# A change to a kernel

A Trainium2 kernel in Tile for eight cores. Each change is traced through the code before it is run; then its result is given, and at the end why.

## The inputs

From the reference program:

~~~python
kernel_name = 'mk_adaln_ffn_d2_seqx_r4_4645cf'
~~~

The reference program's inputs, by name, type and shape, before any split over the cores:

~~~text
x: bfloat16 [16, 256, 256]
cond_1024: bfloat16 [16, 256]
L0_cond_weight_matrix: bfloat16 [512, 256]
L0_cond_W_proj: bfloat16 [256, 256]
L0_cond_b_proj: bfloat16 [256]
L0_ffn_w_gate: bfloat16 [768, 256]
L0_ffn_w_up: bfloat16 [768, 256]
L0_ffn_w_down: bfloat16 [256, 768]
L1_cond_W_z: bfloat16 [256, 256]
L1_cond_U_z: bfloat16 [256, 256]
L1_cond_C_z: bfloat16 [256, 256]
L1_cond_b_z: bfloat16 [256]
L1_cond_W_r: bfloat16 [256, 256]
L1_cond_U_r: bfloat16 [256, 256]
L1_cond_C_r: bfloat16 [256, 256]
L1_cond_b_r: bfloat16 [256]
L1_cond_W: bfloat16 [256, 256]
L1_cond_U: bfloat16 [256, 256]
L1_cond_C: bfloat16 [256, 256]
L1_cond_b: bfloat16 [256]
L1_ffn_gate_w: bfloat16 [256, 8]
L1_ffn_c_fc: bfloat16 [8, 256, 1024]
L1_ffn_fc_bias: bfloat16 [8, 1, 1024]
L1_ffn_c_proj: bfloat16 [8, 1024, 256]
L1_ffn_proj_bias: bfloat16 [8, 1, 256]
~~~

## The kernel

This version passes the check below. Parts that the changes do not touch are left out, as marked.

~~~python
import numpy as np
from concourse import mybir, bass_isa
import concourse.bass as bass
from concourse.masks import make_identity, make_upper_triangular
F32 = mybir.dt.float32
BF = mybir.dt.bfloat16
I16 = mybir.dt.int16
U16 = mybir.dt.uint16
U32 = mybir.dt.uint32
I32 = mybir.dt.int32
A = mybir.AluOpType
AF = mybir.ActivationFunctionType
X = mybir.AxisListType.X
ALL = [list(range(8))]
N_SCAN = 6
TOL = 2.0 ** -6
def input_shard_spec():
    ax = ("core_a", "core_b", "hbm")
    return {
        "x": (ax, None, None),
        "cond_1024": (ax, None),
        "L0_ffn_w_gate": (ax, None),
        "L0_ffn_w_up": (ax, None),
        "L0_ffn_w_down": (ax, None),
    }
def kernel(tc, ins, outs):
    nc = tc.nc
    V, S, G, T, SY = nc.vector, nc.scalar, nc.gpsimd, nc.tensor, nc.sync
    out = outs[0]
    def allgather(*pairs):
        dsts, srcs = pairs[0::2], pairs[1::2]
        with tc.collective(replica_groups=ALL, shared_outs=list(dsts), sems=len(dsts)) as cc:
            incs = [cc.remote_dma_broadcast_einops(d, c, remote_sem=s, repeat="R p f -> S p R f") for d, c, s in zip(dsts, srcs, cc.sems)]
            for d, n, s in zip(dsts, incs, cc.sems):
                cc.wait_inc(s, n, acquire=[d])
    with tc.sbuf_pool(name="const", bufs=1) as cp, tc.psum_pool(name="banks", bufs=1) as pp:
        def bank(i, dt=F32):
            return pp.tile([128, 512 if dt == F32 else 1024], dt, name="bank%d" % i, tag="b%d" % i, bufs=1)
        turn = {}
        def ring(ids, dt=F32):
            turn[ids] = turn.get(ids, -1) + 1
            return bank(ids[turn[ids] % len(ids)], dt)
        GU, TR = (0, 1, 2, 3), (4, 5)
        warm = cp.tile([128, 1], F32, name="warm")
        V.memset(warm[:], 0.0)
        S.activation(warm[:], warm[:], AF.Erf)
        xin = cp.tile([128, 4, 256], BF, name="xin")
        SY.dma_start(out=xin[:], in_=ins["x"][:, :, :].rearrange("b (h p) d -> p (b h) d", p=128))
        wproj = cp.tile([128, 2, 256], BF, name="wproj")
        S.dma_start(out=wproj[:], in_=ins["L0_cond_W_proj"][:, :].rearrange("(k p) c -> p k c", p=128))
        cond = cp.tile([2, 256], BF, name="cond")
        SY.dma_start(out=cond[:], in_=ins["cond_1024"][:, :])
        wcond = cp.tile([128, 4, 256], BF, name="wcond")
        S.dma_start(out=wcond[:], in_=ins["L0_cond_weight_matrix"][:, :].rearrange("(k p) c -> p k c", p=128))
        brow = cp.tile([1, 4, 256], BF, name="brow")
        SY.dma_start(out=brow[:, 0, :], in_=ins["L0_cond_b_proj"][:].unsqueeze(0))
        wgu = cp.tile([96, 2, 256], BF, name="wgu")
        SY.dma_start(out=wgu[:, 0, :], in_=ins["L0_ffn_w_gate"][:, :])
        SY.dma_start(out=wgu[:, 1, :], in_=ins["L0_ffn_w_up"][:, :])
        for i, n in enumerate(("L1_cond_b_z", "L1_cond_b_r", "L1_cond_b")):
            SY.dma_start(out=brow[:, 1 + i, :], in_=ins[n][:].unsqueeze(0))
        wdn = cp.tile([96, 256], BF, name="wdn")
        SY.dma_start(out=wdn[:], in_=ins["L0_ffn_w_down"][:, :].rearrange("h (t c) -> (h t) c", t=3))
        cw = cp.tile([128, 3, 2, 256], BF, name="cw")
        xw = cp.tile([128, 3, 2, 256], BF, name="xw")
        uw = cp.tile([128, 3, 2, 256], BF, name="uw")
# ... lines 67 to 69 left out
        gwb = cp.tile([128, 2, 8], BF, name="gwb")
        SY.dma_start(out=gwb[:], in_=ins["L1_ffn_gate_w"][:, :].rearrange("(k p) c -> p k c", p=128))
        fbrow = cp.tile([64, 128], BF, name="fbrow")
        SY.dma_start(out=fbrow[:], in_=ins["L1_ffn_fc_bias"][:, :, :].rearrange("e o (h p) -> (e o h) p", p=128))
        pbrow = cp.tile([8, 256], BF, name="pbrow")
        SY.dma_start(out=pbrow[:], in_=ins["L1_ffn_proj_bias"][:, :, :].rearrange("e o d -> (e o) d"))
        ltab = nc.inline_tensor(np.tril(np.ones((8, 8), np.float32), -1), name="rank_lt")
        lt = cp.tile([128, 8], F32, name="lt")
        pid = SY.partition_id()
        SY.dma_start(out=lt[:], in_=ltab[bass.ds(pid, 1), :].partition_broadcast(128))
        ident = cp.tile([128, 128], BF, name="ident")
        make_identity(nc, ident[:])
        identf = cp.tile([128, 128], F32, name="identf")
        make_identity(nc, identf[:])
        euler = cp.tile([128, 4], F32, name="euler")
        V.memset(euler[:], float(np.e))
        triu = cp.tile([128, 128], BF, name="triu")
        make_upper_triangular(nc, triu[:], val=1.0, diag=False)
        ones = cp.tile([128, 128], BF, name="ones")
        V.memset(ones[:], 1.0)
        iota8 = cp.tile([128, 8], F32, name="iota8")
        G.iota(iota8[:], [[1, 8]], base=0, channel_multiplier=0, allow_small_or_imprecise_dtypes=True)
        iota120 = cp.tile([128, 120], BF, name="iota120")
        G.iota(iota120[:], [[1, 120]], base=0, channel_multiplier=0, allow_small_or_imprecise_dtypes=True)
        iota16 = cp.tile([128, 128], BF, name="iota16")
        G.iota(iota16[:], [[0, 8], [1, 16]], base=0, channel_multiplier=0, allow_small_or_imprecise_dtypes=True)
        tokv = cp.tile([128, 2], F32, name="tokv")
        G.iota(tokv[:], [[128, 2]], base=0, channel_multiplier=1, allow_small_or_imprecise_dtypes=True)
        thr = cp.tile([128, 8, 4], F32, name="thr")
        G.iota(thr[:].rearrange("p e j -> p (e j)"), [[0, 8], [128, 4]], base=0, channel_multiplier=0, allow_small_or_imprecise_dtypes=True)
        iota15 = cp.tile([1, 15, 8], F32, name="iota15")
        G.iota(iota15[:].rearrange("p b e -> p (b e)"), [[1, 15], [0, 8]], base=0, channel_multiplier=0, allow_small_or_imprecise_dtypes=True)
        p16 = np.arange(128)
        wraps = nc.inline_tensor(np.concatenate([p16[:, None] % 16 == p16[None] % 16, p16[:, None] // 16 == np.arange(8)[None]], 1).astype(np.float32), name="wraps")
        wrapf = cp.tile([128, 136], F32, name="wrapf")
        SY.dma_start(out=wrapf[:], in_=wraps[:, :])
        def after(op, first):
            tc.add_manual_dep(op.ins, first.ins.name, mybir.DependencyInfo(mybir.DependencyClass.Sync, mybir.DependencyReason.DATA), reason="keep the engine free for the critical path")
        def global_max(m, k, nm, also=()):
            ev = cp.tile([128, 8, k], F32, name=nm + "_e")
            allgather(ev[:], m, *also)
            lm = cp.tile([128, k], F32, name=nm + "_l")
            V.tensor_reduce(lm[:], ev[:].rearrange("p r f -> p f r"), X, A.max)
            tp = bank(7)
            T.transpose(tp[0:k, 0:128], lm[:], identf[:])
            cm = cp.tile([k, 1], F32, name=nm + "_c")
            V.tensor_reduce(cm[:], tp[0:k, 0:128], X, A.max)
            T.transpose(tp[:, 128 : 128 + k], cm[:].broadcast_to([k, 128]), identf[0:k, 0:k])
            return tp[:, 128 : 128 + k]
        def scales(g, k, nm):
            s = cp.tile([128, k], F32, name=nm + "_s")
            V.tensor_scalar(s[:], g, 1.0 / 32767.0, 1e-12, A.mult, A.max)
            r = cp.tile([128, k], F32, name=nm + "_r")
            V.reciprocal(r[:], s[:])
            return s, r
        def dequant(w, P, nb, nm, first=None, second=None):
            w3 = w.rearrange("p (n b) -> p n b", b=32)
            am = cp.tile([P, nb], F32, name=nm + "am")
# ... lines 128 to 131 left out
            rs = cp.tile([P, nb], F32, name=nm + "rs")
            V.reciprocal(rs[:], am[:])
            q = cp.tile([P, nb, 32], F32, name=nm + "q", tag="dq_q")
# ... lines 135 to 137 left out
            qi = cp.tile([P, nb, 32], I16, name=nm + "qi", tag="dq_qi")
            V.tensor_scalar(qi[:], q[:], 7.0, -8.0, A.min, A.max)
            qb = cp.tile([P, nb, 32], BF, name=nm + "qb", tag="dq_qb")
            V.tensor_tensor(qb[:], qi[:], am[:].unsqueeze(2).broadcast_to([P, nb, 32]), A.mult)
            return qb[:].rearrange("p n b -> p (n b)")
        Ob = cp.tile([128, 6, 512], BF, name="Ob")
        x1T = cp.tile([128, 2, 512], BF, name="x1T")
        with tc.sbuf_pool(name="l0", bufs=1) as lp:
# ... lines 146 to 149 left out
            xT = lp.tile([128, 2, 512], BF, name="xT")
# ... lines 151 to 157 left out
            condT = cp.tile([128, 2, 2], BF, name="condT")
            S.activation(condT[:].rearrange("p k b -> p (k b)"), sm[:, 0:4], AF.Copy)
            bias = cp.tile([128, 2], F32, name="bias")
# ... lines 161 to 164 left out
            u0 = cp.tile([128, 2, 2], F32, name="u0")
            for c in range(2):
                S.activation(u0[:, c, :], sm[:, 16 + 2 * c : 18 + 2 * c], AF.Identity, bias=bias[:, c : c + 1])
            ue = cp.tile([128, 2, 2], F32, name="ue")
            S.activation(ue[:], u0[:], AF.Erf, scale=float(1.0 / np.sqrt(2.0)))
            ue2 = cp.tile([128, 2, 2], F32, name="ue2")
            G.tensor_scalar(ue2[:], ue[:], 1.0, 0.5, A.add, A.mult)
            uT = cp.tile([128, 2, 2], BF, name="uT")
# ... lines 173 to 176 left out
            uW = cp.tile([128, 2, 2], F32, name="uW")
# ... lines 178 to 186 left out
            lgs = lp.tile([128, 2, 2, 256], F32, name="lgs")
# ... lines 188 to 196 left out
            send1 = lp.tile([128, 384], BF, name="send1")
            V.tensor_copy(send1[:].rearrange("p (i g) -> p g i", g=4), tps)
            gath1 = lp.tile([128, 8, 384], BF, name="gath1")
            lgf = lgs[:].rearrange("p c b t -> p (c b t)")
            mx2 = cp.tile([128, 2], F32, name="mx2")
            for c in range(2):
                V.tensor_reduce(mx2[:, c : c + 1], lgs[:, c].rearrange("p b t -> p (b t)"), X, A.max, apply_absolute_value=True)
            mx = cp.tile([128, 1], F32, name="mx")
# ... lines 205 to 207 left out
            xi = lp.tile([128, 2, 512], I16, name="xi")
            xq = lp.tile([128, 2, 512], BF, name="xq")
# ... lines 210 to 213 left out
            for s_ in range(4):
                d = {}
                for sfx, dt in (("b", BF), ("f", F32)):
                    d["Z" + sfx] = cp.tile([128, 2, 130], dt, name="Z%s%d" % (sfx, s_))
                    G.memset(d["Z" + sfx][:], 1.0)
                    d["HH" + sfx] = cp.tile([128, 2, 130], dt, name="HH%s%d" % (sfx, s_))
# ... lines 220 to 222 left out
            Gs = lp.tile([128, 6, 512], F32, name="Gs")
            Us = lp.tile([128, 6, 512], F32, name="Us")
            mgu = cp.tile([128, 2, 6], F32, name="mgu")
# ... lines 226 to 233 left out
            mgu2 = cp.tile([128, 2], F32, name="mgu2")
# ... lines 235 to 237 left out
            condP = cp.tile([128, 2, 34], BF, name="condP")
            G.memset(condP[:], 0.0)
            sel = cp.tile([1, 34], BF, name="sel")
# ... lines 241 to 244 left out
            vhl = cp.tile([34, 3, 256], BF, name="vhl")
            vf = cp.tile([34, 3, 256], F32, name="vf")
            vhi = cp.tile([34, 3, 256], BF, name="vhi")
# ... lines 248 to 257 left out
            bsel = cp.tile([34, 2, 256], BF, name="bsel")
# ... lines 259 to 261 left out
            uwn = cp.tile([128, 2, 2, 256], BF, name="uwn")
# ... lines 263 to 267 left out
            fb = cp.tile([128, 64], F32, name="fb")
            S.activation(fb[:], fbp, AF.Copy)
            G16 = lp.tile([128, 6, 512], I16, name="G16")
            U16t = lp.tile([128, 6, 512], I16, name="U16t")
            sig = lp.tile([128, 6, 512], F32, name="sig")
            S16 = lp.tile([128, 6, 512], U16, name="S16", tag="s16")
            P = Gs
            mp = cp.tile([128, 7], F32, name="mp")
# ... lines 276 to 290 left out
            mp2 = cp.tile([128, 1], F32, name="mp2")
            V.tensor_reduce(mp2[:], mp[:], X, A.max)
            k1 = cp.tile([128, 1], F32, name="k1")
            V.tensor_scalar(k1[:], sgu[:, 0:1], 1.0 / 65536.0, None, A.mult)
            mp3 = cp.tile([128, 1], F32, name="mp3")
# ... lines 296 to 298 left out
            k2 = cp.tile([128, 1], F32, name="k2")
# ... lines 300 to 304 left out
            send2 = lp.tile([128, 192], BF, name="send2")
            for c in range(2):
                S.activation(send2[:].rearrange("p (h t c) -> p c h t", t=3, c=2)[:, c], tpd[:, c, :].rearrange("p (h t) -> p h t", t=3), AF.Copy)
            gath2 = cp.tile([128, 8, 192], BF, name="gath2")
# ... lines 309 to 326 left out
            GS16 = lp.tile([128, 6, 512], I16, name="GS16", tag="s16")
            O = sig
            mo = cp.tile([128, 6], F32, name="mo")
# ... lines 330 to 336 left out
            mo2 = cp.tile([128, 1], F32, name="mo2")
            V.tensor_reduce(mo2[:], mo[:], X, A.max)
            k3 = cp.tile([128, 1], F32, name="k3")
            V.tensor_tensor(k3[:], sgs[:], sgu[:, 1:2], A.mult)
            mo3 = cp.tile([128, 1], F32, name="mo3")
# ... lines 342 to 344 left out
            k4 = cp.tile([128, 1], F32, name="k4")
            V.tensor_tensor(k4[:], k3[:], ro[:], A.mult)
            O16 = G16
            for m in range(6):
# ... lines 349 to 351 left out
                elif m in (1, 4):
                    G.tensor_scalar(Ob[:, m], O16[:, m], so[:], 0.0, A.mult, A.add)
                else:
                    V.tensor_scalar(Ob[:, m], O16[:, m], so[:], None, A.mult)
            dps = [bank(6), bank(7)]
            for m in range(6):
                for c in range(2):
                    T.matmul(dps[c][:], g2v[:, c * 128 : (c + 1) * 128, m], Ob[:, m], start=m == 0, stop=m == 5)
            for c in range(2):
                V.tensor_tensor(x1T[:, c, :], dps[c][:], xT[:, c, :], A.add)
        ew = cp.tile([128, 8, 4096], BF, name="ew")
        for e in range(8):
            d1 = SY.dma_start(out=ew[:, e, 0:2048].rearrange("p (k h) -> p k h", k=2), in_=ins["L1_ffn_c_fc"][e].rearrange("(k p) h -> p k h", p=128))
            d2 = SY.dma_start(out=ew[:, e, 2048:4096].rearrange("p (k d) -> p k d", k=8), in_=ins["L1_ffn_c_proj"][e].rearrange("(k p) d -> p k d", p=128))
            for d in (d1, d2):
                after(d, late)
        g2v = gath2[:].rearrange("p r (h m) -> p (r h) m", m=6)
        acc = cp.tile([128, 4, 256], F32, name="acc")
        hT2 = cp.tile([128, 512, 2], BF, name="hT2")
        hTb = hT2[:].rearrange("p t k -> p k t")
        hlo = cp.tile([128, 2, 512], BF, name="hlo")
        hf = [cp.tile([128, 2, 130], F32, name="hf%d" % s_) for s_ in range(4)]
        with tc.sbuf_pool(name="gru", bufs=1) as gp_:
            for s_ in range(4):
                st[s_].update(gate_acc[s_], xh=gp_.tile([128, 2, 128], F32, name="xh%d" % s_))
            dmax = gp_.tile([128, 4], F32, name="dmax")
            def wsl(w, g, k, c):
                return w[:, g, k, c * 128 : (c + 1) * 128]
            def inputs_of(s_, g, ps):
                for k in range(2):
                    for c in range(2):
                        T.matmul(ps[:, c, :], wsl(xw, g, k, c), x1T[:, k, s_ * 128 : s_ * 128 + 128], start=False, stop=False, skip_group_check=True)
            def add(w, g, ps, mv):
                for k in range(2):
                    for c in range(2):
                        T.matmul(ps[:, c, :], wsl(w, g, k, c), mv[:, k, 0:128], start=False, stop=True, skip_group_check=True)
            def flat(t):
                return t[:].rearrange("p c t -> p (c t)")
            def recur(s_, Z, HH, dt, hn, before, ph):
                av = gp_.tile([128, 260], F32, name="av%d" % s_, tag="av%d" % s_, bufs=2)
                G.tensor_scalar(av[:], flat(Z), -1.0, 1.0, A.mult, A.add)
                S.activation(HH[:, :, 1:129], ph, AF.Tanh)
                if s_ % 2:
                    G.tensor_copy(HH[:, :, 0:1], before[:, :, 128:129])
                cv = gp_.tile([128, 260], dt, name="cv%d" % s_, tag="cv%d%s" % (s_, "f" if dt == F32 else "b"), bufs=2)
                V.tensor_tensor(cv[:], flat(Z), flat(HH), A.mult)
                V.tensor_tensor_scan(flat(hn), av[:], cv[:], 0.0, A.mult, A.add)
# ... lines 399 to 401 left out
            for it in range(N_SCAN):
                last = it == N_SCAN - 1
                sfx, dt = ("f", F32) if last else ("b", BF)
                for s_ in (0, 2, 1, 3):
                    d = st[s_]
                    hb = hprev[s_]
                    Z, HH = d["Z" + sfx], d["HH" + sfx]
# ... lines 409 to 412 left out
                    else:
                        add(uw, 1, d["pr"], hb)
                        r = gp_.tile([128, 2, 128], BF, name="r%d" % s_, tag="r%d" % s_, bufs=2)
                        S.activation(r[:], d["pr"], AF.Sigmoid)
                        rh = gp_.tile([128, 2, 128], BF, name="rh%d" % s_, tag="rh%d" % s_, bufs=2)
# ... lines 418 to 421 left out
                    hn = hf[s_] if last else gp_.tile([128, 2, 130], BF, name="hn%d" % s_, tag="hn%d" % s_, bufs=2)
# ... lines 423 to 427 left out
                    elif not last:
                        add(uwn, 0, d["pr"], hb)
                        S.activation(d["ph"], d["xh"][:], AF.Copy)
                        dn = gp_.tile([128, 2, 130], BF, name="dn%d" % s_, tag="dn%d" % s_, bufs=2)
# ... lines 432 to 436 left out
                    if last and s_ == 0:
                        over = gp_.tile([128, 4], BF, name="over")
                        V.tensor_scalar(over[:], dmax[:], TOL, None, A.is_gt)
                        T.matmul(misc[0:1, 64:68], ones[:, 0:1], over[:], start=True, stop=True)
                        flag = gp_.tile([1, 1], I32, name="flag")
                        V.tensor_reduce(flag[:], misc[0:1, 64:68], X, A.max)
            pos = (0, 2, 1, 3)
            def split(t):
                c = slice(pos[t] * 128, pos[t] * 128 + 128)
                if t % 2 == 0:
                    S.activation(hTb[:, :, c], hf[t][:, :, 1:129], AF.Copy)
                    G.tensor_tensor(hlo[:, :, c], hf[t][:, :, 1:129], hTb[:, :, c], A.subtract)
                else:
                    V.tensor_copy(hTb[:, :, c], hf[t][:, :, 1:129])
                    V.tensor_tensor(hlo[:, :, c], hf[t][:, :, 1:129], hTb[:, :, c], A.subtract)
# ... lines 452 to 454 left out
            with tc.If(go_on > 0, preferred_fallthrough_block=False):
                with tc.For_i(0, 256):
                    for b in range(2):
                        hq = gp_.tile([128, 2, 256], BF, name="hq")
                        rq = gp_.tile([128, 2, 256], BF, name="rq")
                        for h in range(2):
                            V.tensor_copy(hq[:, :, h * 128 : (h + 1) * 128], hf[2 * b + h][:, :, 0:128])
                        def full(g, mv):
                            ps = bank(7)[:].rearrange("p (c t) -> p c t", c=2)
                            for c in range(2):
                                T.matmul(ps[:, c, :], vhl[:, g, c * 128 : (c + 1) * 128], bsel[:, b, :], start=c == 0, stop=False, skip_group_check=True)
                                for k in range(2):
                                    T.matmul(ps[:, c, :], wsl(xw, g, k, c), x1T[:, k, b * 256 : b * 256 + 256], start=False, stop=False, skip_group_check=True)
                                for k in range(2):
                                    T.matmul(ps[:, c, :], wsl(uw, g, k, c), mv[:, k, :], start=False, stop=k == 1, skip_group_check=True)
                            return ps
# ... lines 471 to 481 left out
        with tc.sbuf_pool(name="rt", bufs=1) as rp:
            lgt = rp.tile([128, 4, 8], F32, name="lgt")
            m8 = rp.tile([128, 4, 8], F32, name="m8")
            i8 = rp.tile([128, 4, 8], U32, name="i8")
            i8f = rp.tile([128, 4, 2], F32, name="i8f")
            oh = rp.tile([128, 4, 2, 8], BF, name="oh")
            dl = rp.tile([128, 4], F32, name="dl")
            pr = rp.tile([128, 4, 2], F32, name="pr")
            cnt = rp.tile([128, 16], F32, name="cnt")
# ... lines 491 to 511 left out
            NB = 15
            cnt_op = V.tensor_copy(cnt[:], tot)
            c8 = rp.tile([128, 8], F32, name="c8")
            V.tensor_tensor(c8[:], cnt[:, 0:8], cnt[:, 8:16], A.add)
            nbc = rp.tile([128, 8, 4], F32, name="nbc")
            V.tensor_tensor(nbc[:], c8[:].unsqueeze(2).broadcast_to([128, 8, 4]), thr[:], A.is_gt)
            nb = rp.tile([128, 8], F32, name="nb")
            V.tensor_reduce(nb[:], nbc[:], X, A.add)
            last_b = rp.tile([128, 8], F32, name="last_b")
            V.tensor_tensor_scan(last_b[:], ones[:, 0:8], nb[:], 0.0, A.mult, A.add)
            base = rp.tile([128, 8], F32, name="base")
            V.tensor_tensor(base[:], last_b[:], nb[:], A.subtract)
            ranks = rp.tile([128, 4, 16], F32, name="ranks")
            V.tensor_copy(ranks[:], rank)
            posf = rp.tile([128, 4, 2, 8], F32, name="posf")
            lr = rp.tile([128, 4, 8], F32, name="lr")
            V.tensor_tensor(lr[:], ranks[:, :, 0:8], ranks[:, :, 8:16], A.add)
            V.scalar_tensor_tensor(lr[:], base[:].unsqueeze(1).broadcast_to([128, 4, 8]), 128.0, lr[:], A.mult, A.add)
            V.tensor_tensor(posf[:], oh[:], lr[:].unsqueeze(2).broadcast_to([128, 4, 2, 8]), A.mult)
            sp = rp.tile([128, 8], F32, name="sp")
            V.tensor_reduce(sp[:], posf[:].rearrange("p t k e -> p (t k) e"), X, A.add)
            hi_i = rp.tile([128, 8], I16, name="hi_i")
            V.tensor_scalar(hi_i[:], sp[:], 1.0 / 16.0, 0.46875, A.mult, A.subtract)
            hi_f = rp.tile([128, 8], F32, name="hi_f")
            V.tensor_copy(hi_f[:], hi_i[:])
            lo_f = rp.tile([128, 8], F32, name="lo_f")
            V.scalar_tensor_tensor(lo_f[:], hi_f[:], -16.0, sp[:], A.mult, A.add)
            LO = rp.tile([128, 8, 128], BF, name="LO")
            HI = rp.tile([128, 8, 120], BF, name="HI")
            HI2 = rp.tile([128, 4, 120], BF, name="HI2")
            inv = bank(6)[:, 0:120]
            todo = [(t, k) for t in (0, 2, 1, 3) for k in range(2)]
            n_mm = 0
            for t, k in todo:
                j = 2 * t + k
                V.tensor_scalar(LO[:, j, :], iota16[:], lo_f[:, j : j + 1], None, A.is_equal)
                V.tensor_scalar(HI[:, j, :], iota120[:], hi_f[:, j : j + 1], tokv[:, pos[t] % 2 : pos[t] % 2 + 1], A.is_equal, A.mult)
                T.matmul(inv, LO[:, j, :], HI[:, j, :], start=n_mm == 0, stop=False)
                n_mm += 1
                if pos[t] >= 2:
                    q = (t // 2) * 2 + k
                    V.tensor_scalar(HI2[:, q, :], iota120[:], hi_f[:, j : j + 1], 256.0, A.is_equal, A.mult)
                    T.matmul(inv, LO[:, j, :], HI2[:, q, :], start=False, stop=(t, k) == todo[-1])
            slot_tok = rp.tile([128, 120], U16, name="slot_tok")
            V.tensor_scalar(slot_tok[:], inv, 2.0, None, A.mult)
            ebc = rp.tile([1, NB, 8], F32, name="ebc")
            V.tensor_tensor(ebc[:], last_b[0:1, :].unsqueeze(1).broadcast_to([1, NB, 8]), iota15[:], A.is_le)
            ebf = rp.tile([1, NB], F32, name="ebf")
            V.tensor_reduce(ebf[:], ebc[:], X, A.add)
            ebi = rp.tile([1, 16], I32, name="ebi")
            V.tensor_scalar(ebi[:, 0:NB], ebf[:], 7.0, None, A.min)
            xs = rp.tile([128, NB * 128, 2], BF, name="xs")
            ys = rp.tile([128, NB * 128, 2], BF, name="ys")
            s0 = 0
            for n in (192, 384, 384, 384, 384, 192):
                G.indirect_copy(xs[:, s0 : s0 + n, :], hT2[:], slot_tok[:, s0 // 16 : (s0 + n) // 16], i_know_this_is_slow=True)
                s0 += n
            def prep(b):
                e = V.value_load(ebi[0:1, b : b + 1], min_val=0, max_val=7)
                wf = rp.tile([128, 2, 1024], BF, name="wf", tag="wf", bufs=2)
                V.tensor_copy(wf[:].rearrange("p k h -> p (k h)"), ew[:, bass.ds(e, 1), 0:2048].rearrange("p a f -> p (a f)"))
                bf_ = rp.tile([128, 8], F32, name="bf_", tag="bf_", bufs=3)
                V.tensor_copy(bf_[:], fb[:, bass.ds(e * 8, 8)])
                wp = rp.tile([128, 8, 256], BF, name="wp", tag="wp", bufs=2)
                V.tensor_copy(wp[:].rearrange("p k h -> p (k h)"), ew[:, bass.ds(e, 1), 2048:4096].rearrange("p a f -> p (a f)"))
                return wf, bf_, wp
            def fc_stage(b, w):
                g = rp.tile([128, 8, 128], BF, name="g", tag="g", bufs=3)
                for q in range(2):
                    ps = ring((0, 1, 2, 3))[:].rearrange("p (h t) -> p h t", h=4)
                    for h4 in range(4):
                        h = 4 * q + h4
                        for k in range(2):
                            T.matmul(ps[:, h4, :], w[0][:, k, h * 128 : (h + 1) * 128], xs[:, b * 128 : (b + 1) * 128, k], start=k == 0, stop=k == 1)
                        S.activation(g[:, h, :], ps[:, h4, :], AF.Gelu, bias=w[1][:, h : h + 1])
                return g
            def proj_stage(b, w, g):
                ps = ring((4, 5))[:, 0:256].rearrange("p (c t) -> p c t", c=2)
                for c in range(2):
                    for h in range(8):
                        T.matmul(ps[:, c, :], w[2][:, h, c * 128 : (c + 1) * 128], g[:, h, :], start=h == 0, stop=h == 7)
                S.activation(ys[:, b * 128 : (b + 1) * 128, :].rearrange("p t c -> p c t"), ps, AF.Copy)
            ws = {0: prep(0), 1: prep(1)}
            gs = {0: fc_stage(0, ws[0])}
            def step(b):
                if b + 2 < NB:
                    ws[b + 2] = prep(b + 2)
                if b + 1 < NB:
                    gs[b + 1] = fc_stage(b + 1, ws[b + 1])
                proj_stage(b, ws[b], gs[b])
            for b in range(3):
                step(b)
            G.tensor_tensor(dl[:], m8[:, :, 1], m8[:, :, 0], A.subtract)
            ed = rp.tile([128, 4], F32, name="ed")
            G.tensor_tensor(ed[:], euler[:], dl[:], A.pow)
            G.tensor_scalar(dl[:], ed[:], 1.0, 0.0, A.add, A.add)
            V.reciprocal(pr[:, :, 0], dl[:])
            V.tensor_tensor(pr[:, :, 1], pr[:, :, 0], ed[:], A.mult)
            cev = rp.tile([128, 8, 16], F32, name="cev")
            allgather(cev[:], cnt[:])
            wrap = rp.tile([128, 136], BF, name="wrap")
            G.tensor_copy(wrap[:], wrapf[:])
            wrap16 = rp.tile([128, 128], BF, name="wrap16")
            G.tensor_scalar(wrap16[:], wrapf[:, 0:128], 16.0, 0.0, A.mult, A.add)
            wr = rp.tile([128, 2, 8, 8], BF, name="wr")
            for i, f in enumerate((hi_f, lo_f)):
                G.tensor_tensor(wr[:, i], f[:].unsqueeze(2).broadcast_to([128, 8, 8]), wrapf[:, 128:136].unsqueeze(1).broadcast_to([128, 8, 8]), A.mult)
            for b in range(3, 6):
                step(b)
            lo = rp.tile([128, 8, 16], F32, name="lo")
            G.tensor_tensor(lo[:], cev[:], lt[:].unsqueeze(2).broadcast_to([128, 8, 16]), A.mult)
            off = rp.tile([128, 16], F32, name="off")
            V.tensor_reduce(off[:], lo[:].rearrange("p r f -> p f r"), X, A.add)
            t1 = rp.tile([128, 8], F32, name="t1")
            V.tensor_reduce(t1[:], cev[:, :, 0:8].rearrange("p r f -> p f r"), X, A.add)
            V.tensor_tensor(off[:, 8:16], off[:, 8:16], t1[:], A.add)
            V.tensor_tensor(ranks[:], ranks[:], off[:].unsqueeze(1).broadcast_to([128, 4, 16]), A.add)
            keep = rp.tile([128, 4, 16], F32, name="keep")
            V.tensor_scalar(keep[:], ranks[:], 1279.5, None, A.is_lt)
            V.tensor_tensor(keep[:], keep[:], oh3, A.mult)
            keep4 = keep[:].rearrange("p t (k e) -> p t k e", k=2)
            for k in range(2):
                V.tensor_tensor(keep4[:, :, k, :], keep4[:, :, k, :], pr[:, :, k : k + 1].broadcast_to([128, 4, 8]), A.mult)
            wk = rp.tile([128, 4, 2], F32, name="wk")
            V.tensor_reduce(wk[:], keep4, X, A.add)
            wtb = rp.tile([128, 4, 8], BF, name="wtb")
            V.tensor_tensor(wtb[:], keep4[:, :, 0, :], keep4[:, :, 1, :], A.add)
            tok_slot = rp.tile([128, 66], U16, name="tok_slot")
            G.memset(tok_slot[:], 0)
            for b in range(6, 9):
                step(b)
            wps = bank(6)[:, 0:64]
            T.matmul(wps, wrap16[:], wr[:, 0].rearrange("p j c -> p (j c)"), start=True, stop=False)
            T.matmul(wps, wrap[:, 0:128], wr[:, 1].rearrange("p j c -> p (j c)"), start=False, stop=True)
            V.tensor_scalar(tok_slot[:, 0:64], wps, 2.0, None, A.mult)
            wtp = bank(7, BF)[0:8, 0:512]
            for t in range(4):
                T.transpose(wtp[:, t * 128 : (t + 1) * 128], wtb[:, t, :], ident[:])
            wT = rp.tile([8, 512], BF, name="wT")
            V.tensor_copy(wT[:], wtp)
            for b in range(9, 12):
                step(b)
            for t in range(4):
                ps = ring((6, 7))[:, 0:256]
                for k in range(2):
                    T.matmul(ps[:, k * 128 : (k + 1) * 128], x1T[:, k, t * 128 : (t + 1) * 128], ident[:], start=k == 0, stop=False, skip_group_check=True)
                T.matmul(ps, wT[:, t * 128 : (t + 1) * 128], pbrow[:], start=False, stop=True, skip_group_check=True)
                V.tensor_copy(acc[:, t, :], ps)
            for b in range(12, NB):
                step(b)
            ob = [rp.tile([128, 256], BF, name="ob%d" % t) for t in range(4)]
            gg = [rp.tile([128, 258, 2], BF, name="gg%d" % t) for t in range(4)]
            for t in range(4):
                G.indirect_copy(gg[t][:], ys[:], tok_slot[:, 16 * t : 16 * t + 17], i_know_this_is_slow=True)
            for t in range(4):
                ps = ring((6, 7))[:].rearrange("p (k d) -> p k d", k=2)
                for k in range(2):
                    for c in range(2):
                        T.matmul(ps[:, k, c * 128 : (c + 1) * 128], gg[t][:, k * 128 : (k + 1) * 128, c], ident[:], start=k == 0 and c == 0, stop=True, skip_group_check=True)
                V.scalar_tensor_tensor(acc[:, t, :], ps[:, 0, :], wk[:, t, 0:1], acc[:, t, :], A.mult, A.add)
                V.scalar_tensor_tensor(ob[t][:], ps[:, 1, :], wk[:, t, 1:2], acc[:, t, :], A.mult, A.add)
            ov = out[:, :, :].rearrange("(r b) (h p) d -> p r (b h) d", r=8, p=128)
            oe = [rp.tile([128, 8, 256], BF, name="oe%d" % t) for t in range(4)]
            for ts in ((0, 1), (2, 3)):
                with tc.collective(replica_groups=ALL, shared_outs=[oe[t][:] for t in ts], sems=len(ts)) as cc:
                    incs = [cc.remote_dma_broadcast_einops(oe[t][:], ob[t][:], remote_sem=cc.sems[i], repeat="R p f -> S p R f") for i, t in enumerate(ts)]
                    for i, t in enumerate(ts):
                        cc.wait_inc(cc.sems[i], incs[i], acquire=[oe[t][:]])
                for t in ts:
                    SY.dma_start(out=ov[:, :, t, :], in_=oe[t][:])
~~~

## The check

Each version is built for the chip and then run in the instruction-level simulator with its race detector on. The run must end, and the outputs must be finite and agree with the reference within bounds. A version can fail by a data race, a semaphore race, a deadlock, NaN or inf, wrong values, a read of memory that it has not written, or a refusal by the build. The simulator fills memory that was never written with NaN and refuses most reads of bytes that still belong to an earlier tile. Tile gives a tile its slot at its first write; tiles of one tag take their slots in the order in which the code first writes them, while other ready work may be reordered; a deadlock over slots is found when the kernel is built. The race detector takes semaphore waits and drains, with what follows from them, as order. Queue order serves between TensorE's matmuls and transposes, except in the row-tile case below; on another engine it does not order a compute instruction's write after an earlier compute instruction's read, whatever the distance. It also counts as data races, when nothing orders them, two engines on one PSUM bank and 32-partition quadrant, reads included; two matmuls from different row tiles of one tiling mode into one bank and quadrant; and two Pool instructions in which different Q7 cores both read or both write the same 16 partitions, the cores being counted from each operand's start partition. A wait on an engine's compute instruction covers its earlier compute instructions. Most reads of SBUF or PSUM bytes last written under another tensor's name are refused, padding included.

## Change 1, to the kernel above

~~~diff
--- before.py
+++ after.py
@@ -89,20 +89,21 @@
         V.memset(ones[:], 1.0)
         iota8 = cp.tile([128, 8], F32, name="iota8")
         G.iota(iota8[:], [[1, 8]], base=0, channel_multiplier=0, allow_small_or_imprecise_dtypes=True)
-        iota120 = cp.tile([128, 120], BF, name="iota120")
-        G.iota(iota120[:], [[1, 120]], base=0, channel_multiplier=0, allow_small_or_imprecise_dtypes=True)
-        iota16 = cp.tile([128, 128], BF, name="iota16")
-        G.iota(iota16[:], [[0, 8], [1, 16]], base=0, channel_multiplier=0, allow_small_or_imprecise_dtypes=True)
-        tokv = cp.tile([128, 2], F32, name="tokv")
-        G.iota(tokv[:], [[128, 2]], base=0, channel_multiplier=1, allow_small_or_imprecise_dtypes=True)
-        thr = cp.tile([128, 8, 4], F32, name="thr")
-        G.iota(thr[:].rearrange("p e j -> p (e j)"), [[0, 8], [128, 4]], base=0, channel_multiplier=0, allow_small_or_imprecise_dtypes=True)
-        iota15 = cp.tile([1, 15, 8], F32, name="iota15")
-        G.iota(iota15[:].rearrange("p b e -> p (b e)"), [[1, 15], [0, 8]], base=0, channel_multiplier=0, allow_small_or_imprecise_dtypes=True)
-        p16 = np.arange(128)
-        wraps = nc.inline_tensor(np.concatenate([p16[:, None] % 16 == p16[None] % 16, p16[:, None] // 16 == np.arange(8)[None]], 1).astype(np.float32), name="wraps")
-        wrapf = cp.tile([128, 136], F32, name="wrapf")
-        SY.dma_start(out=wrapf[:], in_=wraps[:, :])
+        def table(shape, pattern, cm, dt, nm):
+            t = cp.tile(shape, dt, name=nm)
+            flat_t = t[:] if len(shape) == 2 else t[:].rearrange("p a b -> p (a b)")
+            G.iota(flat_t, pattern, base=0, channel_multiplier=cm, allow_small_or_imprecise_dtypes=True)
+            return t
+        iota120 = table([128, 120], [[1, 120]], 0, BF, "iota120")
+        iota16 = table([128, 16], [[1, 16]], 0, BF, "iota16")
+        iota128 = table([128, 128], [[1, 128]], 0, BF, "iota128")
+        thr = table([128, 8, 4], [[0, 8], [128, 4]], 0, F32, "thr")
+        iota15 = table([128, 15, 8], [[1, 15], [0, 8]], 0, F32, "iota15")
+        slot_id = table([128, 15], [[128, 15]], 1, F32, "slot_id")
+        tokv = cp.tile([128, 2, 2, 2], F32, name="tokv")
+        for k in range(2):
+            for a in range(2):
+                G.iota(tokv[:, :, a, k], [[128, 2]], base=0, channel_multiplier=1, allow_small_or_imprecise_dtypes=True)
         def after(op, first):
             tc.add_manual_dep(op.ins, first.ins.name, mybir.DependencyInfo(mybir.DependencyClass.Sync, mybir.DependencyReason.DATA), reason="keep the engine free for the critical path")
         def global_max(m, k, nm, also=()):
@@ -536,40 +537,44 @@
             V.tensor_copy(hi_f[:], hi_i[:])
             lo_f = rp.tile([128, 8], F32, name="lo_f")
             V.scalar_tensor_tensor(lo_f[:], hi_f[:], -16.0, sp[:], A.mult, A.add)
-            LO = rp.tile([128, 8, 128], BF, name="LO")
+            LO = rp.tile([128, 8, 16], BF, name="LO")
+            V.tensor_tensor(LO[:], lo_f[:].unsqueeze(2).broadcast_to([128, 8, 16]), iota16[:].unsqueeze(1).broadcast_to([128, 8, 16]), A.is_equal)
+            LO1 = rp.tile([128, 8, 16], BF, name="LO1")
+            V.tensor_tensor(LO1[:], LO[:], tokv[:].rearrange("p a b k -> p (a b k)").unsqueeze(2).broadcast_to([128, 8, 16]), A.mult)
+            LO2 = rp.tile([128, 8, 16], BF, name="LO2")
+            G.tensor_scalar(LO2[:], LO[:], 256.0, 0.0, A.mult, A.add)
             HI = rp.tile([128, 8, 120], BF, name="HI")
-            HI2 = rp.tile([128, 4, 120], BF, name="HI2")
-            inv = bank(6)[:, 0:120]
-            todo = [(t, k) for t in (0, 2, 1, 3) for k in range(2)]
-            n_mm = 0
-            for t, k in todo:
-                j = 2 * t + k
-                V.tensor_scalar(LO[:, j, :], iota16[:], lo_f[:, j : j + 1], None, A.is_equal)
-                V.tensor_scalar(HI[:, j, :], iota120[:], hi_f[:, j : j + 1], tokv[:, pos[t] % 2 : pos[t] % 2 + 1], A.is_equal, A.mult)
-                T.matmul(inv, LO[:, j, :], HI[:, j, :], start=n_mm == 0, stop=False)
-                n_mm += 1
-                if pos[t] >= 2:
-                    q = (t // 2) * 2 + k
-                    V.tensor_scalar(HI2[:, q, :], iota120[:], hi_f[:, j : j + 1], 256.0, A.is_equal, A.mult)
-                    T.matmul(inv, LO[:, j, :], HI2[:, q, :], start=False, stop=(t, k) == todo[-1])
+            for a in range(2):
+                hi_op = V.tensor_tensor(HI[:, 4 * a : 4 * a + 4], hi_f[:, 4 * a : 4 * a + 4].unsqueeze(2).broadcast_to([128, 4, 120]), iota120[:].unsqueeze(1).broadcast_to([128, 4, 120]), A.is_equal)
+            inv = bank(5)[:, 0:120]
+            for j in range(8):
+                T.matmul(inv, LO1[:, j].unsqueeze(1).broadcast_to([128, 8, 16]), HI[:, j, :], start=j == 0, stop=False)
+            for j in (2, 3, 6, 7):
+                T.matmul(inv, LO2[:, j].unsqueeze(1).broadcast_to([128, 8, 16]), HI[:, j, :], start=False, stop=j == 7)
             slot_tok = rp.tile([128, 120], U16, name="slot_tok")
             V.tensor_scalar(slot_tok[:], inv, 2.0, None, A.mult)
+            cev = rp.tile([128, 8, 16], F32, name="cev")
+            allgather(cev[:], cnt[:])
             ebc = rp.tile([1, NB, 8], F32, name="ebc")
-            V.tensor_tensor(ebc[:], last_b[0:1, :].unsqueeze(1).broadcast_to([1, NB, 8]), iota15[:], A.is_le)
+            V.tensor_tensor(ebc[:], last_b[0:1, :].unsqueeze(1).broadcast_to([1, NB, 8]), iota15[0:1], A.is_le)
             ebf = rp.tile([1, NB], F32, name="ebf")
             V.tensor_reduce(ebf[:], ebc[:], X, A.add)
             ebi = rp.tile([1, 16], I32, name="ebi")
             V.tensor_scalar(ebi[:, 0:NB], ebf[:], 7.0, None, A.min)
             xs = rp.tile([128, NB * 128, 2], BF, name="xs")
-            ys = rp.tile([128, NB * 128, 2], BF, name="ys")
-            s0 = 0
-            for n in (192, 384, 384, 384, 384, 192):
-                G.indirect_copy(xs[:, s0 : s0 + n, :], hT2[:], slot_tok[:, s0 // 16 : (s0 + n) // 16], i_know_this_is_slow=True)
-                s0 += n
+            for s0 in range(0, NB * 128, 480):
+                G.indirect_copy(xs[:, s0 : s0 + 480, :], hT2[:], slot_tok[:, s0 // 16 : s0 // 16 + 30], i_know_this_is_slow=True)
+            accs = [bank(6), bank(7)]
+            acc = [accs[t // 2][:, (t % 2) * 256 : (t % 2) * 256 + 256] for t in range(4)]
+            for t in range(4):
+                for k in range(2):
+                    T.matmul(acc[t][:, k * 128 : (k + 1) * 128], x1T[:, k, t * 128 : (t + 1) * 128], ident[:], start=t % 2 == 0 and k == 0, stop=False, skip_group_check=True)
             def prep(b):
                 e = V.value_load(ebi[0:1, b : b + 1], min_val=0, max_val=7)
                 wf = rp.tile([128, 2, 1024], BF, name="wf", tag="wf", bufs=2)
-                V.tensor_copy(wf[:].rearrange("p k h -> p (k h)"), ew[:, bass.ds(e, 1), 0:2048].rearrange("p a f -> p (a f)"))
+                op = V.tensor_copy(wf[:].rearrange("p k h -> p (k h)"), ew[:, bass.ds(e, 1), 0:2048].rearrange("p a f -> p (a f)"))
+                if b == 0:
+                    after(op, hi_op)
                 bf_ = rp.tile([128, 8], F32, name="bf_", tag="bf_", bufs=3)
                 V.tensor_copy(bf_[:], fb[:, bass.ds(e * 8, 8)])
                 wp = rp.tile([128, 8, 256], BF, name="wp", tag="wp", bufs=2)
@@ -578,7 +583,7 @@
             def fc_stage(b, w):
                 g = rp.tile([128, 8, 128], BF, name="g", tag="g", bufs=3)
                 for q in range(2):
-                    ps = ring((0, 1, 2, 3))[:].rearrange("p (h t) -> p h t", h=4)
+                    ps = ring((0, 1, 2))[:].rearrange("p (h t) -> p h t", h=4)
                     for h4 in range(4):
                         h = 4 * q + h4
                         for k in range(2):
@@ -586,44 +591,48 @@
                         S.activation(g[:, h, :], ps[:, h4, :], AF.Gelu, bias=w[1][:, h : h + 1])
                 return g
             def proj_stage(b, w, g):
-                ps = ring((4, 5))[:, 0:256].rearrange("p (c t) -> p c t", c=2)
-                for c in range(2):
-                    for h in range(8):
-                        T.matmul(ps[:, c, :], w[2][:, h, c * 128 : (c + 1) * 128], g[:, h, :], start=h == 0, stop=h == 7)
-                S.activation(ys[:, b * 128 : (b + 1) * 128, :].rearrange("p t c -> p c t"), ps, AF.Copy)
+                ps = ring((3, 4))[:, 0:256]
+                for h in range(8):
+                    T.matmul(ps, g[:, h, :], w[2][:, h, :], start=h == 0, stop=h == 7)
+                y = rp.tile([128, 256], BF, name="y", tag="y", bufs=3)
+                S.activation(y[:], ps, AF.Copy, scale=w_slot[:, b : b + 1])
+                return y
+            def spread(b):
+                o1 = rp.tile([128, 512], BF, name="o1", tag="o1", bufs=3)
+                G.tensor_scalar(o1[:], tok_slot[:, 0], slot_id[:, b : b + 1], 0.0, A.is_equal, A.add)
+                o2 = rp.tile([128, 512], BF, name="o2", tag="o2", bufs=3)
+                G.scalar_tensor_tensor(o2[:], tok_slot[:, 1], slot_id[:, b : b + 1], o1[:], A.is_equal, A.add)
+                return o2
+            def combine(b, o, y):
+                for t in range(4):
+                    T.matmul(acc[t], o[:, t * 128 : (t + 1) * 128], y[:], start=False, stop=b == NB - 1, skip_group_check=True)
             ws = {0: prep(0), 1: prep(1)}
             gs = {0: fc_stage(0, ws[0])}
-            def step(b):
-                if b + 2 < NB:
-                    ws[b + 2] = prep(b + 2)
-                if b + 1 < NB:
-                    gs[b + 1] = fc_stage(b + 1, ws[b + 1])
-                proj_stage(b, ws[b], gs[b])
-            for b in range(3):
-                step(b)
+            hib = rp.tile([128, 2, 8], BF, name="hib")
+            G.tensor_scalar(hib[:, 0], hi_f[:], 16.0, 0.0, A.mult, A.add)
+            G.tensor_copy(hib[:, 1], lo_f[:])
+            tok_slot = rp.tile([128, 2, 512], F32, name="tok_slot")
+            for k in range(2):
+                ps = bank(3 + k)
+                for t in range(4):
+                    for i in range(2):
+                        T.matmul(ps[:, t * 128 : (t + 1) * 128], hib[:, i, 2 * t + k : 2 * t + k + 1].broadcast_to([128, 128]), ident[:], start=i == 0, stop=i == 1)
+                S.activation(tok_slot[:, k], ps[:], AF.Copy)
             G.tensor_tensor(dl[:], m8[:, :, 1], m8[:, :, 0], A.subtract)
             ed = rp.tile([128, 4], F32, name="ed")
             G.tensor_tensor(ed[:], euler[:], dl[:], A.pow)
             G.tensor_scalar(dl[:], ed[:], 1.0, 0.0, A.add, A.add)
-            V.reciprocal(pr[:, :, 0], dl[:])
+            op = V.reciprocal(pr[:, :, 0], dl[:])
+            after(op, hi_op)
             V.tensor_tensor(pr[:, :, 1], pr[:, :, 0], ed[:], A.mult)
-            cev = rp.tile([128, 8, 16], F32, name="cev")
-            allgather(cev[:], cnt[:])
-            wrap = rp.tile([128, 136], BF, name="wrap")
-            G.tensor_copy(wrap[:], wrapf[:])
-            wrap16 = rp.tile([128, 128], BF, name="wrap16")
-            G.tensor_scalar(wrap16[:], wrapf[:, 0:128], 16.0, 0.0, A.mult, A.add)
-            wr = rp.tile([128, 2, 8, 8], BF, name="wr")
-            for i, f in enumerate((hi_f, lo_f)):
-                G.tensor_tensor(wr[:, i], f[:].unsqueeze(2).broadcast_to([128, 8, 8]), wrapf[:, 128:136].unsqueeze(1).broadcast_to([128, 8, 8]), A.mult)
-            for b in range(3, 6):
-                step(b)
             lo = rp.tile([128, 8, 16], F32, name="lo")
-            G.tensor_tensor(lo[:], cev[:], lt[:].unsqueeze(2).broadcast_to([128, 8, 16]), A.mult)
+            op = V.tensor_tensor(lo[:], cev[:], lt[:].unsqueeze(2).broadcast_to([128, 8, 16]), A.mult)
+            after(op, hi_op)
             off = rp.tile([128, 16], F32, name="off")
             V.tensor_reduce(off[:], lo[:].rearrange("p r f -> p f r"), X, A.add)
             t1 = rp.tile([128, 8], F32, name="t1")
-            V.tensor_reduce(t1[:], cev[:, :, 0:8].rearrange("p r f -> p f r"), X, A.add)
+            op = V.tensor_reduce(t1[:], cev[:, :, 0:8].rearrange("p r f -> p f r"), X, A.add)
+            after(op, hi_op)
             V.tensor_tensor(off[:, 8:16], off[:, 8:16], t1[:], A.add)
             V.tensor_tensor(ranks[:], ranks[:], off[:].unsqueeze(1).broadcast_to([128, 4, 16]), A.add)
             keep = rp.tile([128, 4, 16], F32, name="keep")
@@ -632,50 +641,57 @@
             keep4 = keep[:].rearrange("p t (k e) -> p t k e", k=2)
             for k in range(2):
                 V.tensor_tensor(keep4[:, :, k, :], keep4[:, :, k, :], pr[:, :, k : k + 1].broadcast_to([128, 4, 8]), A.mult)
-            wk = rp.tile([128, 4, 2], F32, name="wk")
-            V.tensor_reduce(wk[:], keep4, X, A.add)
+            wk = rp.tile([128, 8], F32, name="wk")
+            V.tensor_reduce(wk[:], keep4.rearrange("p t k e -> p (t k) e"), X, A.add)
             wtb = rp.tile([128, 4, 8], BF, name="wtb")
             V.tensor_tensor(wtb[:], keep4[:, :, 0, :], keep4[:, :, 1, :], A.add)
-            tok_slot = rp.tile([128, 66], U16, name="tok_slot")
-            G.memset(tok_slot[:], 0)
-            for b in range(6, 9):
-                step(b)
-            wps = bank(6)[:, 0:64]
-            T.matmul(wps, wrap16[:], wr[:, 0].rearrange("p j c -> p (j c)"), start=True, stop=False)
-            T.matmul(wps, wrap[:, 0:128], wr[:, 1].rearrange("p j c -> p (j c)"), start=False, stop=True)
-            V.tensor_scalar(tok_slot[:, 0:64], wps, 2.0, None, A.mult)
-            wtp = bank(7, BF)[0:8, 0:512]
+            blk_i = rp.tile([128, 8], I16, name="blk_i")
+            op = V.tensor_scalar(blk_i[:], hi_f[:], 0.125, 0.4375, A.mult, A.subtract)
+            after(op, hi_op)
+            blk = rp.tile([128, 8], F32, name="blk")
+            V.tensor_copy(blk[:], blk_i[:])
+            inb = rp.tile([128, 8], F32, name="inb")
+            V.scalar_tensor_tensor(inb[:], blk[:], -128.0, sp[:], A.mult, A.add)
+            IN = rp.tile([128, 8, 128], BF, name="IN")
+            V.tensor_tensor(IN[:], inb[:].unsqueeze(2).broadcast_to([128, 8, 128]), iota128[:].unsqueeze(1).broadcast_to([128, 8, 128]), A.is_equal)
+            BW = rp.tile([128, 8, NB], BF, name="BW")
+            V.tensor_tensor(BW[:], blk[:].unsqueeze(2).broadcast_to([128, 8, NB]), iota15[:, :, 0].unsqueeze(1).broadcast_to([128, 8, NB]), A.is_equal)
+            V.tensor_tensor(BW[:], BW[:], wk[:].unsqueeze(2).broadcast_to([128, 8, NB]), A.mult)
+            wps = bank(5)[:, 0:NB]
+            for j in range(8):
+                T.matmul(wps, IN[:, j, :], BW[:, j, :], start=j == 0, stop=j == 7)
+            w_slot = rp.tile([128, NB], F32, name="w_slot")
+            V.tensor_copy(w_slot[:], wps)
+            wtp = bank(5, BF)[0:8, 0:512]
             for t in range(4):
                 T.transpose(wtp[:, t * 128 : (t + 1) * 128], wtb[:, t, :], ident[:])
             wT = rp.tile([8, 512], BF, name="wT")
             V.tensor_copy(wT[:], wtp)
-            for b in range(9, 12):
-                step(b)
-            for t in range(4):
-                ps = ring((6, 7))[:, 0:256]
-                for k in range(2):
-                    T.matmul(ps[:, k * 128 : (k + 1) * 128], x1T[:, k, t * 128 : (t + 1) * 128], ident[:], start=k == 0, stop=False, skip_group_check=True)
-                T.matmul(ps, wT[:, t * 128 : (t + 1) * 128], pbrow[:], start=False, stop=True, skip_group_check=True)
-                V.tensor_copy(acc[:, t, :], ps)
-            for b in range(12, NB):
-                step(b)
+            for t in range(4):
+                T.matmul(acc[t], wT[:, t * 128 : (t + 1) * 128], pbrow[:], start=False, stop=False, skip_group_check=True)
+            late_c = None
+            for b in range(NB):
+                if b + 2 < NB:
+                    ws[b + 2] = prep(b + 2)
+                if b + 1 < NB:
+                    gs[b + 1] = fc_stage(b + 1, ws[b + 1])
+                o = spread(b)
+                y = proj_stage(b, ws[b], gs[b])
+                if late_c is not None:
+                    combine(*late_c)
+                late_c = (b, o, y)
+            combine(*late_c)
             ob = [rp.tile([128, 256], BF, name="ob%d" % t) for t in range(4)]
-            gg = [rp.tile([128, 258, 2], BF, name="gg%d" % t) for t in range(4)]
-            for t in range(4):
-                G.indirect_copy(gg[t][:], ys[:], tok_slot[:, 16 * t : 16 * t + 17], i_know_this_is_slow=True)
-            for t in range(4):
-                ps = ring((6, 7))[:].rearrange("p (k d) -> p k d", k=2)
-                for k in range(2):
-                    for c in range(2):
-                        T.matmul(ps[:, k, c * 128 : (c + 1) * 128], gg[t][:, k * 128 : (k + 1) * 128, c], ident[:], start=k == 0 and c == 0, stop=True, skip_group_check=True)
-                V.scalar_tensor_tensor(acc[:, t, :], ps[:, 0, :], wk[:, t, 0:1], acc[:, t, :], A.mult, A.add)
-                V.scalar_tensor_tensor(ob[t][:], ps[:, 1, :], wk[:, t, 1:2], acc[:, t, :], A.mult, A.add)
+            for t in range(4):
+                if t % 2 == 0:
+                    V.tensor_copy(ob[t][:], acc[t])
+                else:
+                    S.activation(ob[t][:], acc[t], AF.Copy)
             ov = out[:, :, :].rearrange("(r b) (h p) d -> p r (b h) d", r=8, p=128)
             oe = [rp.tile([128, 8, 256], BF, name="oe%d" % t) for t in range(4)]
-            for ts in ((0, 1), (2, 3)):
-                with tc.collective(replica_groups=ALL, shared_outs=[oe[t][:] for t in ts], sems=len(ts)) as cc:
-                    incs = [cc.remote_dma_broadcast_einops(oe[t][:], ob[t][:], remote_sem=cc.sems[i], repeat="R p f -> S p R f") for i, t in enumerate(ts)]
-                    for i, t in enumerate(ts):
-                        cc.wait_inc(cc.sems[i], incs[i], acquire=[oe[t][:]])
-                for t in ts:
-                    SY.dma_start(out=ov[:, :, t, :], in_=oe[t][:])
+            with tc.collective(replica_groups=ALL, shared_outs=[oe[t][:] for t in range(4)], sems=4) as cc:
+                incs = [cc.remote_dma_broadcast_einops(oe[t][:], ob[t][:], remote_sem=cc.sems[t], repeat="R p f -> S p R f") for t in range(4)]
+                for t in range(4):
+                    cc.wait_inc(cc.sems[t], incs[t], acquire=[oe[t][:]])
+            for t in range(4):
+                (SY if t % 2 == 0 else S).dma_start(out=ov[:, :, t, :], in_=oe[t][:])
~~~

### Trace

1. Inventory of the diff.
- Constants: `table` builds `iota120`, `iota16` (now 16 wide), `iota128`, `thr`, `iota15` (now 128 partitions) and `slot_id`; `tokv` becomes [128,2,2,2]; `wraps` and `wrapf` go.
- Inverse table: `LO`, `LO1`, `LO2` of [128,8,16], `HI` in two writes, `inv` moves from bank 6 to bank 5.
- `allgather(cev[:], cnt[:])` moves up; gathers become four of 480.
- `acc` is rebound to halves of banks 6 and 7 and seeded with x1T.
- Rings: fc (0,1,2), proj (3,4); new tags y, o1, o2, bufs 3.
- `tok_slot` becomes [128,2,512] F32 through banks 3 and 4.
- Slot weights: `blk`, `inb`, `IN`, `BW`, `wps` and `w_slot`; bank 5 for `wps` and `wtp`.
- One block loop with delayed `combine`; `ys` and `gg` go; one output collective with four semaphores.

2. Token ids. Does the new `tokv` match the order of hT2? `split` stores tile t at `pos[t] * 128`, pos = (0,2,1,3). Flattened "(a b k)", j = 2t+k with t = 2·first + a, and the value is 128·first + p. So t=0 gives p, t=1 gives p, t=2 gives 128+p, t=3 gives 128+p. LO2 adds 256 for j in (2,3,6,7), that is t=1 and t=3: 256+p and 384+p. These equal pos·128+p. Values reach 255 and 256, exact in BF. The ids agree.

3. Matmul into `inv`. The stationary operand is `LO1[:, j]` repeated [128,8,16], 128 columns, column m holding lo = m % 16, the same layout the old iota16 pattern gave. Dim 0 still steps one partition and the repeat is a step of 0 in a free dim. Twelve matmuls, start only at j=0, stop at the last j=7. Empty slots give 0, so `slot_tok` is fully written. Gathers: 4·480 = 1920 = 15·128, with 30 columns each ending at column 120. All of xs is covered.

4. Does the shared-bank accumulator lose partial sums? Bank 6 holds acc[0], acc[1]; bank 7 the other two. `start=t % 2 == 0 and k == 0` fires at t=0 and t=2 only. The Trainium skill's PSUM page says that flag clears the bits of the whole bank on the written quadrants, and that a matmul without it overwrites where a bit is clear. So t=0,k=1 and t=1,k=0,1 overwrite, and all later ones into bank 6 add; bank 7 goes likewise with t=2 and t=3. No later start touches banks 6 or 7: `inv`, `wps`, `wtp` use 5, the rings use 0 to 4, and ring((6,7)) is gone. The sums survive.

5. `tok_slot`: each ps column range gets hib[:,0] with start, then hib[:,1] adding. With hib broadcast over M and ident as moving, ps[m,n] = 16·hi[n] + lo[n]. 16·hi reaches 1904 with hi below 128, exact in BF; lo is at most 15. Starting t=1 clears bits, not t=0's finished data. The result is the slot of token n on every partition. It is copied by ScalarE into SBUF, which GpSimd may read.

6. `spread` at b=0: o1 = (slot0 == p); at b=7: compare with 896+p; at b=14: 1792+p. o2 adds the second choice. Shapes are [128,512] with [128,1] scalars. Both ops are on Pool in SBUF, all operands starting at partition 0, so each core stays on its own 16 partitions. Is `G.scalar_tensor_tensor` a legal Pool form? The printed kernel only has it on VectorE; the Trainium skill does not say for Pool. This remains a build risk.

7. Slot weights. blk = round(hi/8 − 0.4375): hi=7 gives 0.4375 to 0, hi=8 gives 0.5625 to 1, hi=119 gives 14.4375 to 14. inb = sp − 128·blk, in 0..127. IN^T·BW gives [slot in block, block], one nonzero term per slot because slots are unique. Kept weight zero drops overflow tokens. The weight rounds to BF, about 2^-9, like y's own BF rounding.

8. proj now has g[:,h,:] stationary, so ps is [slot, 256], and `scale=w_slot[:, b : b + 1]` is per slot. The scalar engine page allows a per-partition scale operand. combine: o [slot, token] stationary by y [slot, d] gives [token, d] in acc[t]. Bias and residual use t in x1T order, and j = 2t+k does too. Values agree.

9. Slots and deadlock. wf and wp, bufs 2: at b=0 prep(2) reuses wp(0), freed by proj(0), which depends on wp(0), g(0) and bank 3, not on prep(2). Bank 3 is freed by the `tok_slot` copy. At b=2 proj reuses bank 3 after y(0), which needs w_slot, written before the loop. y(3) needs combine(0), issued at step 1 after proj(1); o2 likewise. At b=14 no prep or fc is issued and the final combine follows. Do the `after` edges close a cycle? Every one points from a later op back to hi_op, which depends on none of them. No cycle.

10. Bank conflict at the end: `V.tensor_copy(ob[t][:], acc[t])` for t=0 and `S.activation` for t=1 both read bank 6. Unordered, the race detector would count it. Both slices belong to the one tile accs[0], and Tile serialises two engines on one bank within a tensor; the same edge orders the PE writes before the reads. Bank 5's inv, wps and wtp are separate tiles of one tag, ordered by release.

11. Reads before writes: cev is written by the collective, with `acquire=[d]`, before `lo`. `lt` is still loaded. w_slot and tok_slot exist before the loop calls them. iota15[0:1] fits [1,15,8]. The old cp `acc` tile is never written nor read in printed lines. oe is released to remote writers through shared_outs and acquired per semaphore before each output DMA; S is a legal DMA issuer.

12. Space: removed roughly ys 7680, gg 4128, LO 1280 net, HI2 960, wrapf 544; added tok_slot nearly 4 KiB, o1/o2 6144, IN 2048, y 1536, iota128 256. Growth is not positive.

13. Weighing: the arithmetic agrees, and accumulators and slots close. What stays open is builder acceptance: Pool scalar_tensor_tensor first, then the repeated stationary pattern. The riskiest new access is the mixed V and S read of one accumulator bank, closed by its being one tile `accs[t // 2]`. The forecast is a pass.

Verdict before the run: it passes the check (chance of passing: 73 in 100).

### Result

The version was refused by the build.

~~~text
AssertionError: matmul: the stationary operand (lhsT) lowers to [[128, 128], [0, 8], [1, 16]], which must be a [K, M] pattern with exactly one free dimension (got 3 dims including the partition dim); slice or rearrange lhsT so its free dims merge (the compiler back end: "RHS AP can only have one free dimension")
~~~

## Trying a fix

The message is about the stationary operand of the twelve `inv` matmuls. `LO1` and `LO2` are now [128, 8, 16], 128 elements per partition, so `LO1[:, j].unsqueeze(1).broadcast_to([128, 8, 16])` lowers to the partition dim [128, 128] and the free dims [0, 8] and [1, 16]. A step of 0 before a step of 1 cannot merge, while the builder wants one free dim. Step 3 read this repeat as legal. The first matmul already fails; the four on `LO2` have the same form. The repair tried here stores the eight copies: `iota16` gets its old 128 columns again and the three tables become [128, 8, 128], so each slice is one run. They take tag `g`, whose three slots have exactly that size, so no space is added for them. `hib[...].broadcast_to([128, 128])` is one free dim, like `cm` in `global_max`, and stays.

~~~diff
--- before.py
+++ after.py
@@ -96,5 +96,5 @@
             return t
         iota120 = table([128, 120], [[1, 120]], 0, BF, "iota120")
-        iota16 = table([128, 16], [[1, 16]], 0, BF, "iota16")
+        iota16 = table([128, 128], [[0, 8], [1, 16]], 0, BF, "iota16")
         iota128 = table([128, 128], [[1, 128]], 0, BF, "iota128")
         thr = table([128, 8, 4], [[0, 8], [128, 4]], 0, F32, "thr")
@@ -538,9 +538,9 @@
             lo_f = rp.tile([128, 8], F32, name="lo_f")
             V.scalar_tensor_tensor(lo_f[:], hi_f[:], -16.0, sp[:], A.mult, A.add)
-            LO = rp.tile([128, 8, 16], BF, name="LO")
-            V.tensor_tensor(LO[:], lo_f[:].unsqueeze(2).broadcast_to([128, 8, 16]), iota16[:].unsqueeze(1).broadcast_to([128, 8, 16]), A.is_equal)
-            LO1 = rp.tile([128, 8, 16], BF, name="LO1")
-            V.tensor_tensor(LO1[:], LO[:], tokv[:].rearrange("p a b k -> p (a b k)").unsqueeze(2).broadcast_to([128, 8, 16]), A.mult)
-            LO2 = rp.tile([128, 8, 16], BF, name="LO2")
+            LO = rp.tile([128, 8, 128], BF, name="LO", tag="g", bufs=3)
+            V.tensor_tensor(LO[:], lo_f[:].unsqueeze(2).broadcast_to([128, 8, 128]), iota16[:].unsqueeze(1).broadcast_to([128, 8, 128]), A.is_equal)
+            LO1 = rp.tile([128, 8, 128], BF, name="LO1", tag="g", bufs=3)
+            V.tensor_tensor(LO1[:], LO[:], tokv[:].rearrange("p a b k -> p (a b k)").unsqueeze(2).broadcast_to([128, 8, 128]), A.mult)
+            LO2 = rp.tile([128, 8, 128], BF, name="LO2", tag="g", bufs=3)
             G.tensor_scalar(LO2[:], LO[:], 256.0, 0.0, A.mult, A.add)
             HI = rp.tile([128, 8, 120], BF, name="HI")
@@ -549,7 +549,7 @@
             inv = bank(5)[:, 0:120]
             for j in range(8):
-                T.matmul(inv, LO1[:, j].unsqueeze(1).broadcast_to([128, 8, 16]), HI[:, j, :], start=j == 0, stop=False)
+                T.matmul(inv, LO1[:, j, :], HI[:, j, :], start=j == 0, stop=False)
             for j in (2, 3, 6, 7):
-                T.matmul(inv, LO2[:, j].unsqueeze(1).broadcast_to([128, 8, 16]), HI[:, j, :], start=False, stop=j == 7)
+                T.matmul(inv, LO2[:, j, :], HI[:, j, :], start=False, stop=j == 7)
             slot_tok = rp.tile([128, 120], U16, name="slot_tok")
             V.tensor_scalar(slot_tok[:], inv, 2.0, None, A.mult)
~~~

Every stationary slice is now 128 adjacent elements with unchanged values. The first three `g` slots go to `LO`, `LO1`, `LO2`; all their readers are written before `fc_stage(0)`, so the first activations can wait for them without a cycle. Space falls by 768 bytes per partition for the tables and grows by 224 for `iota16`. The build stopped early, so a later refusal may still show, above all `G.scalar_tensor_tensor` on Pool. That is the main doubt. Chance of passing: 66 in 100.

The patched version was refused by the build.

~~~text
ValueError: I-1825: Engine Pool is invalid for TensorScalarPtr instruction. Must be DVE. A scalar_tensor_tensor runs only on the Vector engine (DVE), and the compiler refuses the program. Use nc.vector.scalar_tensor_tensor
~~~

### A second try, on top of the first

The first refusal is gone: the build no longer names `lhsT`, so the widened tables cured that fault. Another one that it hid now shows. The message names engine Pool and a `TensorScalarPtr` instruction from a `scalar_tensor_tensor`. The printed code has one on Pool: the second instruction of `spread`, `G.scalar_tensor_tensor(o2[:], ...)`, new with change 1. Step 6 named it as a risk. The fused compare and add has to run on VectorE, where `lr`, `lo_f` and `inb` already use this form. `V` takes the same operands: two SBUF tensors starting at partition 0, and `slot_id` as the pointer scalar. `o1` stays a `G.tensor_scalar`, a form that `Ob` uses with `so[:]`. All other printed `scalar_tensor_tensor` calls are on `V`.

~~~diff
--- before.py
+++ after.py
@@ -602,5 +602,5 @@
                 G.tensor_scalar(o1[:], tok_slot[:, 0], slot_id[:, b : b + 1], 0.0, A.is_equal, A.add)
                 o2 = rp.tile([128, 512], BF, name="o2", tag="o2", bufs=3)
-                G.scalar_tensor_tensor(o2[:], tok_slot[:, 1], slot_id[:, b : b + 1], o1[:], A.is_equal, A.add)
+                V.scalar_tensor_tensor(o2[:], tok_slot[:, 1], slot_id[:, b : b + 1], o1[:], A.is_equal, A.add)
                 return o2
             def combine(b, o, y):
~~~

The refused instruction moves to the engine that the message asks for, with equal values. Even if VectorE reaches `o2` of block b only after the `wp` copy of block b+2, which waits for `proj_stage(b)`, that needs no `o2` of block b, and `combine(b)` comes later, so no cycle arises. The Pool to Vector edge through `o1` is Tile's. Left over are a Pool `is_equal` with a pointer scalar, space, and bank use in left-out lines. Chance of passing: 72 in 100.

The patched version passed the check.

The run confirms both repairs together; the patched version was not run on a chip. It cures both faults, since the program now has a one-run stationary slice and a legal engine. It gives up the 16-column `LO` tables and Pool for `o2`; `g` of block 0 also waits for the slot of `LO`. Keeping Pool by a `tensor_scalar` compare and a `tensor_tensor` add is another place, which no run tested.

## Why change 1 failed

The deciding rule comes from the builder: without DoubleRow, a stationary operand must lower to one partition dim and one free dim. Two free dims of more than one element each merge only if the outer step equals the inner step times the inner count, here 16; the repeat has step 0. Before the change the `iota16` pattern wrote the repeat into memory, and `LO` was 128 wide.

The hidden fault has its own rule, also from the build: a `scalar_tensor_tensor` runs only on VectorE. Before the change every printed one was issued on `V`.

On a chip. The build refuses this version, so no program exists and nothing reaches a chip.

The trace in hindsight. Step 3 visited the line and closed it wrongly: "Dim 0 still steps one partition and the repeat is a step of 0 in a free dim." That sentence is true but does not make the operand legal: the step only tested the partition dim against a rule, and never wrote out the step and count pairs to see whether the free dims merge. Every stationary operand in the replaced code's printed lines has one free dim. Step 5's `hib[...].broadcast_to([128, 128])` is also a stationary broadcast, but its free dims come down to one, and it stands unchanged in the patched version, which passed.

Step 6 asked the right question about `G.scalar_tensor_tensor` and left it open; the second build answered it with a refusal. Step 13 ranked that risk first and the repeated stationary pattern second, and forecast a pass over both. The build met the second one first, because the `inv` matmuls are written before the first call of `spread`.

Step 12's reckoning left out small tiles such as `BW` and `slot_id`.

To carry over. When a change feeds a matmul's stationary operand from a broadcast or rearranged view, write out its step and count pairs and check that the free dims merge into one; a step-0 repeat of a run longer than one element does not. When it issues an instruction form on an engine that did not issue it before, moved there or new, check that this engine takes the form: `scalar_tensor_tensor` is for VectorE only.
